# A change to a kernel

A Trainium2 kernel in raw Bass. Each change is traced through the code before it is run; then its result is given, and at the end why.

## The inputs

From the reference program:

~~~python
kernel_name = 'mk_recurrent_d1_jaxref_r8_22ec8c'
~~~

The reference program's inputs, by name, type and shape:

~~~text
L0_attn_x: float32 [4, 1024, 128]
L0_attn_Wqkv: float32 [384, 128]
L0_attn_Wout: float32 [128, 128]
L0_ffn_wqkv: float32 [2, 128, 1536]
L0_ffn_q_scale: float32 [2, 64]
L0_ffn_k_scale: float32 [2, 64]
L0_ffn_wo: float32 [2, 512, 128]
L0_ffn_ln_g: float32 [2, 128]
L0_ffn_ln_b: float32 [2, 128]
L0_ffn_w1: float32 [2, 128, 682]
L0_ffn_b1: float32 [2, 682]
L0_ffn_w2: float32 [2, 341, 128]
L0_ffn_b2: float32 [2, 128]
~~~

## The kernel

This version passes the check below. Parts that the changes do not touch are left out, as marked.

~~~python
from contextlib import ExitStack
import numpy as np
import concourse.bass as bass
from concourse import mybir
from concourse.alu_op_type import AluOpType as ALU
ACT = mybir.ActivationFunctionType
AX_X = mybir.AxisListType.X
F32 = mybir.dt.float32
F32R = mybir.dt.float32r
BF16 = mybir.dt.bfloat16
I32 = mybir.dt.int32
P = 128
BATCH, SEQ, DIM = 4, 1024, 128
TOKENS = BATCH * SEQ
TILES = TOKENS // P
TPB = SEQ // P
CHUNK = 512
CHUNKS = TOKENS // CHUNK
CPB = SEQ // CHUNK
ROW = SEQ + 1
DEPTH = 2
HEADS, HD, WIN = 8, 64, 64
INNER = HEADS * HD
HID = int(DIM * 4 * 2 / 3)
PARTS = [(c, min(P, HID - c)) for c in range(0, HID, P)]
NPART = len(PARTS)
AH, AHD, ABLK = 16, 8, 32
GROUPS, INGRP = 4, 4
BLKS = P // ABLK
VW = AHD + 1
NEG = -1e30
EPS = 1e-5
MAGIC = float(0x5F3759DF)
def live(n, k, count):
    return not isinstance(n, int) or 0 <= n + k < count
def wait(eng, sem, value):
    if not isinstance(value, int) or value > 0:
        eng.wait_ge(sem, value)
def steps(eng, first, start, stop, last, step):
    for n in range(first, start):
        step(n, n % 2)
    with eng.Fori(0, (stop - start) // 2) as it:
        for u in range(2):
            step(it * 2 + (start + u), (start + u) % 2)
    for n in range(stop, last + 1):
        step(n, n % 2)
def pairs(eng, count, body):
    body(0)
    with eng.Fori(1, count) as it:
        body(it)
def build(nc, a, out):
    with ExitStack() as ctx:
        def sb(name, shape, dt=F32):
            return ctx.enter_context(nc.sbuf_tensor(name, shape, dt))
        def sem(name):
            return ctx.enter_context(nc.semaphore(name))
        X = sb("X", [P, TOKENS])
        XS = [sb(f"XS{i}", [P, BATCH * ROW]) for i in range(2)]
        D = sb("D", [P, TOKENS])
        A_OUT = sb("A_OUT", [P, TOKENS])
# ... lines 61 to 72 left out
        raw = sb("raw", [P, 3 * INNER])
        wqkv = sb("wqkv", [P, 2, 3 * INNER], F32R)
# ... lines 75 to 78 left out
        raw1 = sb("raw1", [P, 2 * HID])
        w1 = sb("w1", [P, 2, 2 * HID], F32R)
        w2 = sb("w2", [P, NPART, DIM])
        vecs = sb("vecs", [P, 3])
        b1 = sb("b1", [P, 2 * NPART])
        bias1 = sb("bias1", [P, 2 * NPART])
# ... lines 85 to 98 left out
        V = sb("V", [P, 2, INNER])
        VB = sb("VB", [P, 2, INNER])
# ... lines 101 to 122 left out
        ps = ctx.enter_context(nc.psum_tensor("ps", [P, 8, CHUNK], F32))
# ... lines 124 to 127 left out
        ffn_in = sem("ffn_in")
# ... lines 129 to 136 left out
        wqkv_hi = sem("wqkv_hi")
        wqkv_made = sem("wqkv_made")
        w1_hi = sem("w1_hi")
        w1_made = sem("w1_made")
        bias_mm = sem("bias_mm")
# ... lines 142 to 145 left out
        ln_rstd = sem("ln_rstd")
# ... lines 147 to 149 left out
        xs_dma = sem("xs_dma")
# ... lines 151 to 153 left out
        ffn_a = sem("ffn_a")
# ... lines 155 to 157 left out
        x_new = sem("x_new")
# ... lines 159 to 187 left out
        l_kn = sem("l_kn")
# ... lines 189 to 192 left out
        l_tr = sem("l_tr")
# ... lines 194 to 206 left out
        l_y = sem("l_y")
# ... lines 208 to 212 left out
        block = ctx.enter_context(nc.Block())
        def x_before_local(L):
            return CHUNKS + L * (TILES + CHUNKS)
        def x_before_ffn(L):
            return x_before_local(L) + TILES
        N_CONST = 9
        N_FFN = 3 + NPART
        NEWTON = 12
        def rstd_before(L, j):
            return NEWTON * (1 + L * CHUNKS + j)
        def xs_before_local(L):
            return 32 * (CHUNKS + L * (TILES + CHUNKS))
        def xs_before_ffn(L):
            return xs_before_local(L) + 32 * TILES
        SPLITS_BEFORE_L = [L * TILES for L in range(DEPTH)]
        def shifted(xs, j, width):
            per = SEQ // width
            return xs[:, bass.ds((j // per) * ROW + (j % per) * width, width)]
        def part(t, j, width):
            return t[:, bass.ds(j * width, width)]
        def hd(ap):
            return ap.rearrange("p (h d) -> p h d", h=HEADS)
        @block.sync
        def _(sp):
# ... lines 237 to 243 left out
            def load_attn(L):
                sp.dma_start(raw[:], a["wqkv"][L]).then_inc(attn_in, 16)
                sp.dma_start(scales[:], a["scales"][L]).then_inc(attn_in, 16)
            def load_wo(L):
                sp.dma_start(wo[:], a["wo"][L].rearrange("(c p) n -> p c n", p=P)).then_inc(wo_in, 16)
            def load_ffn(L):
                sp.dma_start(raw1[:], a["w1"][L]).then_inc(ffn_in, 16)
                for c, (u, n) in enumerate(PARTS):
                    sp.dma_start(w2[0:n, c, :], a["w2"][L, u:u + n, :]).then_inc(ffn_in, 16)
                sp.dma_start(vecs[:], a["vecs"][L]).then_inc(ffn_in, 16)
                sp.dma_start(b1[:], a["b1"][L]).then_inc(ffn_in, 16)
            def held(value):
                return value if isinstance(value, int) else sp.snap(value)
            def copy_shifted(xs, j, width, done):
                per = SEQ // width
                col, src, done = held((j // per) * ROW + (j % per) * width), held(j * width), held(done)
                late = held(col + 1)
                sp.wait_ge(x_new, done)
                sp.dma_start(xs[0:64, bass.ds(col, width)], X[0:64, bass.ds(src, width)]).then_inc(xs_dma, 16)
                sp.dma_start(xs[64:P, bass.ds(late, width)], X[64:P, bass.ds(src, width)]).then_inc(xs_dma, 16)
            load_wo(0)
            load_ffn(0)
            sp.wait_ge(awt_made, 1)
            load_attn(0)
            with sp.Fori(0, CHUNKS) as j:
                copy_shifted(XS[0], j, CHUNK, j + 1)
            for L in range(DEPTH):
                if L + 1 < DEPTH:
                    sp.wait_ge(wqkv_made, 1 + L)
                    load_attn(L + 1)
                def back(n, par):
                    nxt = 1 - par
                    base = L * TILES
                    turned, done = held(2 * (base + n + 1)), held(base + n + 1)
                    scored, pv1 = held(2 * (base + n)), held(base + n)
                    if live(n, 0, TILES):
                        sp.wait_ge(l_tre, turned)
                        wait(sp, l_score, scored)
                        sp.dma_start(kT[:, nxt, :, 0:WIN], kT[:, par, :, P:P + WIN]).then_inc(k_prev[nxt], 16)
                        sp.wait_ge(l_ve, done)
                        sp.dma_start(VB[64:P, par, :], V[0:64, par, :]).then_inc(v_prev[par], 16)
                        wait(sp, l_o, pv1)
                        sp.dma_start(VB[0:64, nxt, :], V[64:P, par, :]).then_inc(v_prev[nxt], 16)
                    if live(n, -2, TILES):
                        copy_shifted(XS[1], n - 2, P, x_before_local(L) + n - 1)
                if L == 0:
                    sp.wait_ge(zeros_made, 2)
                    sp.wait_ge(windows_zero, 1)
                    sp.dma_start(kT[:, 0, :, 0:WIN], kT[:, 1, :, P:P + WIN]).then_inc(k_prev[0], 16)
                    sp.dma_start(VB[0:64, 0, :], V[64:P, 1, :]).then_inc(v_prev[0], 16)
                steps(sp, 0, 2, TILES, TILES + 1, back)
                sp.wait_ge(x_new, x_before_ffn(L))
                if L + 1 < DEPTH:
                    load_wo(L + 1)
                    with sp.Fori(0, CHUNKS) as j:
                        copy_shifted(XS[0], j, CHUNK, x_before_ffn(L) + 1 + j)
                    load_ffn(L + 1)
            for half in range(2):
                sp.dma_start(part(x_in, half, TOKENS // 2), part(a["xT"], half, TOKENS // 2)).then_inc(gate_x, 16)
            with sp.Fori(0, CHUNKS) as j:
                col, made = held(j * CHUNK), held(j + 1)
                sp.wait_ge(gate_out, made)
                sp.dma_start(out[:, bass.ds(col, CHUNK)], x_in[:, bass.ds(col, CHUNK)]).then_inc(stored, 16)
            sp.wait_ge(k_prev[0], 16 * (TILES * DEPTH // 2 + 1))
            sp.wait_ge(v_prev[0], 32 * TILES * DEPTH // 2 + 16)
            sp.wait_ge(stored, 16 * CHUNKS)
        @block.tensor
        def _(pe):
            def mm(o, l, r, start=True, stop=True):
                return nc.tensor.matmul(o, l, r, start=start, stop=stop, skip_group_check=True)
            def mm3(o, l_hi, l_lo, r_hi, r_lo):
                mm(o, l_hi, r_hi, True, False)
                mm(o, l_hi, r_lo, False, False)
                return mm(o, l_lo, r_hi, False, True)
            def turn(o, i):
                return nc.tensor.matmul(o, i, ident[:], is_transpose=True, start=True, stop=True,
                                        skip_group_check=True)
            def norm_stats(r, src):
                base = r * CHUNKS
                def step(j, par):
                    if live(j, 0, CHUNKS):
                        wait(pe, ln_centred, (base + j - 1) if not isinstance(j, int) or j > 1 else 0)
                        mm(ps[:, par, :], mean_w[:], src(j)).then_inc(ln_mean, 1)
                    if live(j, -1, CHUNKS):
                        pe.wait_ge(ln_squared, base + j)
                        for k in range(4):
                            last = mm(ps[:, 2, bass.ds((j - 1) * 4 + k, 1)], sq[:, 1 - par, k * P:(k + 1) * P], mean_c[:])
                        last.then_inc(ln_var, 1)
                steps(pe, 0, 2, CHUNKS, CHUNKS, step)
            def norm_bcast(n, par, base, bank):
                pe.wait_ge(ln_diag, base + n + 1)
                mm(ps[:, bank, :], ones[:], diag[:, par, :]).then_inc(ln_bcast, 1)
            pe.wait_ge(const_made, 1)
            pe.wait_ge(lnx_in, 16 * CHUNKS)
            norm_stats(0, lambda j: part(D, j, CHUNK))
            def a_project(j, par):
# ... lines 340 to 345 left out
                if live(j, 2, CHUNKS):
                    wait(pe, x_new, j + 1)
                    norm_bcast(j + 2, par, 0, 4 + par)
            pe.wait_ge(const_in, 16 * N_CONST)
# ... lines 350 to 395 left out
            for L in range(DEPTH):
# ... lines 397 to 401 left out
                def project(c, hi, lo, made):
                    mm3(ps[:, c, :], hi, lo, wqkv[:, 0, c * INNER:(c + 1) * INNER],
                        wqkv[:, 1, c * INNER:(c + 1) * INNER]).then_inc(made, 1)
                def transposed(n, par, src, ready):
                    pe.wait_ge(ready, base + n + 1)
                    for c in range(4):
                        last = turn(ps[:, 3, c * P:(c + 1) * P], src[:, par, c * P:(c + 1) * P])
                    last.then_inc(l_tr, 1)
                def local(n, par):
# ... lines 411 to 442 left out
                    if live(n, 2, TILES):
                        wait(pe, l_kn, base + n + 2)
                        project(1, *now, l_qk)
                    if live(n, 0, TILES):
# ... lines 447 to 454 left out
                    if live(n, -2, TILES):
                        if not live(n, 0, TILES):
                            pe.wait_ge(x_new, x_before_local(L) + n - 2)
                        pe.wait_ge(l_oe, base + n - 1)
                        if live(n, 0, TILES):
# ... lines 460 to 473 left out
                                    vv = (V if w else VB)[:, nxt, h * HD:(h + 1) * HD]
                                    last = mm(ps[64 * grp:64 * grp + 64, 7, s * P + 64 * w:s * P + 64 * w + 64],
                                              vv, pT[:, grp, s * P + 64 * w:s * P + 64 * w + 64])
                        last.then_inc(l_o, 1)
                def live_mask(n):
                    if isinstance(n, int):
                        return min(n % TPB, 1)
                    k = n % TPB
                    return ((k + TPB - 1) // TPB)
                steps(pe, -2, 2, TILES - 2, TILES + 1, local)
                pe.wait_ge(ffn_in, 16 * N_FFN * (L + 1))
                for c in range(2 * NPART):
                    u, n = PARTS[c % NPART]
                    u += (c // NPART) * HID
                    last = mm(ps[0:n, 7, c:c + 1], raw1[:, u:u + n], vecs[:, 1:2])
                last.then_inc(bias_mm, 1)
                pe.wait_ge(xs_dma, xs_before_ffn(L))
                pe.wait_ge(w1_made, 1 + L)
                fb, nb = L * CHUNKS, (1 + L) * CHUNKS
                def ffn(j, par):
                    def up(c):
                        if live(j, 0, CHUNKS):
                            u, n = PARTS[c]
                            for side, off in ((0, HID), (1, 0)):
                                if side == 0:
                                    wait(pe, ffn_gelu, NPART * (fb + j - 1) + c + 1)
                                else:
                                    wait(pe, ffn_hid, NPART * (fb + j - 1) + c + 1)
                                w = slice(off + u, off + u + n)
                                mm3(ps[0:n, 2 + 2 * c + side, :], w1[:, 0, w], w1[:, 1, w], split[:, par, 0, :],
                                    split[:, par, 1, :]).then_inc(ffn_a if side else ffn_g, 1)
                    if live(j, 3, CHUNKS):
                        wait(pe, ln_scaled, fb + j + 2)
                        if live(j, 2, CHUNKS):
                            pe.wait_ge(ln_rstd, rstd_before(L, j + 2) + 1)
                        mm(ps[:, 0, :], mean_w[:], shifted(XS[1], j + 3, CHUNK)).then_inc(ln_mean, 1)
                    if live(j, 0, CHUNKS):
                        pe.wait_ge(ffn_lo, fb + j + 1)
                    up(0)
                    up(1)
                    if live(j, 3, CHUNKS):
                        pe.wait_ge(ln_squared, nb + j + 4)
                        for k in range(4):
                            last = mm(ps[:, 0, k:k + 1], sq[:, 1 - par, k * P:(k + 1) * P], mean_c[:])
                        last.then_inc(ln_var, 1)
                    up(2)
                    if live(j, 2, CHUNKS):
                        if live(j, 3, CHUNKS):
                            pe.wait_ge(ln_rstd, rstd_before(L, j + 3) + 1)
                        norm_bcast(j + 2, par, nb, 0)
                    if live(j, -1, CHUNKS):
                        wait(pe, x_new, (x_before_ffn(L) + j - 1) if not isinstance(j, int) or j > 1 else 0)
                        for c, (u, n) in enumerate(PARTS):
                            pe.wait_ge(ffn_hid, NPART * (fb + j - 1) + c + 1)
                            last = mm(ps[:, 1, :], w2[0:n, c, :], hid[0:n, c, :], c == 0, c == NPART - 1)
                        last.then_inc(ffn_y, 1)
                steps(pe, -3, 3, CHUNKS - 3, CHUNKS, ffn)
        @block.scalar
        def _(act):
            def norm_stats(r):
                base = r * CHUNKS
                def step(j, par):
                    act.wait_ge(ln_centred, base + j + 1)
                    wait(act, ln_var, base + j - 1)
                    nc.scalar.activation(sq[:, par, :], part(D, j, CHUNK), ACT.Square).then_inc(ln_squared, 1)
                steps(act, 0, 2, CHUNKS, CHUNKS - 1, step)
            norm_stats(0)
            def a_project(j, par):
                act.wait_ge(x_new, j + 1)
                wait(act, a_qk_mm, 4 * (j - 1))
                nc.scalar.activation(split[:, par, 0, :], part(X, j, CHUNK), ACT.Copy).then_inc(a_hi, 1)
# ... lines 545 to 570 left out
            for L in range(DEPTH):
                base = L * TILES
                def local(n, par):
                    nxt = 1 - par
                    def square(c):
                        act.wait_ge(l_qk, 2 * (base + n + 2) + c + 1)
                        wait(act, l_norm, base + n + 2)
                        nc.scalar.activation(sq[:, c, :], ps[:, c, :], ACT.Square).then_inc(l_sq, 1)
                    def turned_probs(grp):
                        act.wait_ge(l_pT, 2 * (base + n - 1) + grp + 1)
                        nc.scalar.activation(pT[:, grp, :], ps[:, 6, :], ACT.Copy).then_inc(l_pTe, 1)
                    if live(n, 2, TILES):
                        square(0)
                    if live(n, 0, TILES):
                        act.wait_ge(l_tr, 2 * (base + n) + 1)
                        nc.scalar.activation(qT[:, par, :, :], ps[:, 3, :].rearrange("p (c t) -> p c t", c=4),
                                             ACT.Copy).then_inc(l_tre, 1)
                    if live(n, 0, TILES):
                        act.wait_ge(l_v, base + n + 1)
                        wait(act, l_o, base + n - 1)
                        if live(n, -1, TILES):
                            act.wait_ge(v_prev[nxt], 32 * ((base + n - 1) // 2 + 1))
                        nc.scalar.activation(V[:, par, :], ps[:, 2, :], ACT.Copy).then_inc(l_ve, 1)
                    if live(n, -1, TILES):
                        wait(act, l_o, base + n - 1)
                        turned_probs(0)
                    if live(n, 0, TILES):
                        act.wait_ge(l_tr, 2 * (base + n) + 2)
                        nc.scalar.activation(kT[:, par, :, WIN:WIN + P], ps[:, 3, :].rearrange("p (c t) -> p c t", c=4),
                                             ACT.Copy).then_inc(l_tre, 1)
                    if live(n, 2, TILES):
                        square(1)
                    if live(n, -1, TILES):
                        turned_probs(1)
                    if live(n, -2, TILES):
                        act.wait_ge(l_o, base + n - 1)
                        wait(act, l_y, base + n - 3)
                        nc.scalar.activation(oT[:, par, :], ps[:, 7, :], ACT.Copy).then_inc(l_oe, 1)
                    if live(n, 0, TILES):
                        for grp in range(2):
                            act.wait_ge(l_max, 2 * (base + n) + grp + 1)
                            for s in range(4):
                                nc.scalar.activation(prob[:, par, grp, s * P:(s + 1) * P],
                                                     ps[:, 4 + grp, s * P:(s + 1) * P], ACT.Exp,
                                                     bias=nmax[:, par, grp * 4 + s:grp * 4 + s + 1],
                                                     accum_out=rsum[:, par, grp * 4 + s:grp * 4 + s + 1]).then_inc(l_exp, 1)
                steps(act, -2, 4, TILES - 2, TILES + 1, local)
                fb, nb = L * CHUNKS, (1 + L) * CHUNKS
                def ffn(j, par):
                    if live(j, 3, CHUNKS):
                        act.wait_ge(ln_centred, nb + j + 4)
                        act.wait_ge(ln_var, nb + j + 2)
                        nc.scalar.activation(sq[:, 1 - par, :], part(D, j + 3, CHUNK), ACT.Square).then_inc(ln_squared, 1)
                    if live(j, 0, CHUNKS):
                        for c, (u, n) in enumerate(PARTS):
                            act.wait_ge(ffn_g, NPART * (fb + j) + c + 1)
                            wait(act, ffn_hid, NPART * (fb + j - 1) + c + 1)
                            nc.scalar.activation(gel[c][0:n, :], ps[0:n, 2 + 2 * c, :], ACT.Gelu,
                                                 bias=bias1[0:n, NPART + c:NPART + c + 1]).then_inc(ffn_gelu, 1)
                    if live(j, 2, CHUNKS):
                        act.wait_ge(ln_scaled, fb + j + 3)
                        wait(act, ffn_a, NPART * (fb + j + 1))
                        nc.scalar.activation(split[:, par, 0, :], tA[:], ACT.Copy).then_inc(ffn_hi, 1)
                act.wait_ge(w1_made, 1 + L)
                steps(act, -3, 1, CHUNKS - 3, CHUNKS - 1, ffn)
            def silu(j, par):
                act.wait_ge(x_new, x_before_ffn(DEPTH - 1) + j + 1)
                nc.scalar.activation(part(X, j, CHUNK), part(X, j, CHUNK), ACT.Silu).then_inc(gate_silu, 1)
            steps(act, 0, 0, CHUNKS, CHUNKS - 1, silu)
        @block.vector
        def _(dve):
            v = nc.vector
            def rsqrt(s, t, sem, uses, s_in, low=None):
                links = [0]
                def link(ins):
                    links[0] += 1
                    ins.then_inc(sem, 1)
                    dve.wait_ge(sem, uses * NEWTON + links[0])
# ... lines 649 to 660 left out
            def newt_u(s):
                return newt[:, 1, 0:s.shape[1]]
            def split_into(slot, src, width, made, value):
                hi, lo = split[:, slot, 0, 0:width], split[:, slot, 1, 0:width]
                v.tensor_copy(hi, src).then_inc(split_hi, 1)
                dve.wait_ge(split_hi, value + 1)
                v.tensor_tensor(lo, src, hi.bitcast(F32), ALU.subtract).then_inc(made, 1)
            def norm_stats(r, src):
                base = r * CHUNKS
                def step(j, par):
                    dve.wait_ge(ln_mean, base + j + 1)
                    v.tensor_tensor(part(D, j, CHUNK), src(j), ps[:, par, :], ALU.subtract).then_inc(ln_centred, 1)
                steps(dve, 0, 0, CHUNKS, CHUNKS - 1, step)
            def norm_rstd(r):
                dve.wait_ge(ln_var, (r + 1) * CHUNKS)
                rsqrt(rstd[:], newt[:, 0, :], ln_rstd, r, ps[:, 2, 0:TILES])
            dve.wait_ge(ones_made, 1)
            v.tensor_scalar(mean_c[:], ones[:, 0:1], 1.0 / DIM, None, ALU.mult)
            v.tensor_scalar(mean_w[:], ones[:], 1.0 / DIM, None, ALU.mult).then_inc(const_made, 1)
            def clear_first(xs):
                for b in range(BATCH):
                    last = v.memset(xs[64:P, b * ROW:b * ROW + 1], 0.0)
                last.then_inc(zeros_made, 1)
# ... lines 684 to 686 left out
            dve.wait_ge(const_in, 16 * N_CONST)
            v.tensor_copy(awt[:, 0, :], raw[:, 0:4 * P]).then_inc(awt_hi, 1)
            v.tensor_copy(ident_bf[:], ident[:])
            v.tensor_copy(lmask[:], mask_in[:, 0:2 * CHUNK])
            v.tensor_copy(amask[:], mask_in[:, 2 * CHUNK:2 * CHUNK + P])
            dve.wait_ge(awt_hi, 1)
            v.tensor_tensor(awt[:, 1, :], raw[:, 0:4 * P], awt[:, 0, :].bitcast(F32), ALU.subtract).then_inc(awt_made, 1)
            norm_rstd(0)
            def a_project(j, par):
# ... lines 696 to 702 left out
                if live(j, 1, CHUNKS):
                    dve.wait_ge(ln_bcast, j + 2)
                    v.tensor_tensor(part(X, j + 1, CHUNK), part(D, j + 1, CHUNK), ps[:, 4 + nxt, :],
                                    ALU.mult).then_inc(x_new, 1)
                rotated(0, tA)
                rotated(1, tB)
                if live(j, 1, CHUNKS):
                    dve.wait_ge(a_hi, j + 2)
                    dve.wait_ge(x_new, j + 2)
                    v.tensor_tensor(split[:, nxt, 1, :], part(X, j + 1, CHUNK), split[:, nxt, 0, :].bitcast(F32),
                                    ALU.subtract).then_inc(a_split, 1)
# ... lines 714 to 716 left out
            def a_tile(n, par):
                nxt = 1 - par
                if live(n, 1, TILES):
                    dve.wait_ge(a_score, n + 2)
                    sc = ps[:, 0:4, 0:P].rearrange("p g (h k) -> p g h k", h=INGRP)
                    v.tensor_reduce(amax[:, nxt, :], sc, AX_X, ALU.max).then_inc(a_max, 1)
                    dve.wait_ge(a_max, n + 2)
                    wait(dve, a_pT, n)
# ... lines 725 to 735 left out
                    o = ps[:, 6, 0:AH * VW].rearrange("p (h c) -> p h c", h=AH)
                    v.reciprocal(rinvA[:, par, :], o[:, :, AHD]).then_inc(a_rinv, 1)
                    dve.wait_ge(a_rinv, n + 1)
                    wait(dve, a_oT, n - 1)
                    v.tensor_tensor(oA[:, par, :].rearrange("p (h c) -> p h c", h=AH), o[:, :, 0:AHD],
                                    rinvA[:, par, :].unsqueeze(2).broadcast_to([P, AH, AHD]), ALU.mult).then_inc(a_on, 1)
            steps(dve, -1, 3, TILES - 1, TILES - 1, a_tile)
            dve.wait_ge(a_done, TILES)
            clear_first(XS[1])
            def attn_weights(L):
                dve.wait_ge(attn_in, 32 * (L + 1))
                v.tensor_copy(wqkv[:, 0, :], raw[:]).then_inc(wqkv_hi, 1)
                for i in range(2):
                    sc = scales[:, i, :].unsqueeze(1).broadcast_to([P, TPB, HD])
                    tab, rot = [t.rearrange("p i (n d) -> p i n d", d=HD) for t in (ltab, lrot)]
                    v.tensor_tensor(rot[:, 2 * i], tab[:, 2 * i], sc, ALU.mult)
                    for half in range(2):
                        d, o = slice(32 * half, 32 * half + 32), slice(32 - 32 * half, 64 - 32 * half)
                        last = v.tensor_tensor(rot[:, 2 * i + 1, :, d], tab[:, 2 * i + 1, :, d], sc[:, :, o], ALU.mult)
                dve.wait_ge(wqkv_hi, 1 + L)
                v.tensor_tensor(wqkv[:, 1, :], raw[:], wqkv[:, 0, :].bitcast(F32), ALU.subtract).then_inc(wqkv_made, 1)
            def ffn_weights(L):
                dve.wait_ge(ffn_in, 16 * N_FFN * (L + 1))
                v.tensor_scalar(w1[:, 0, :], raw1[:], vecs[:, 0:1], None, ALU.mult).then_inc(w1_hi, 1)
                dve.wait_ge(bias_mm, 1 + L)
                n_last = PARTS[-1][1]
                full = lambda t: t.rearrange("p (s c) -> p s c", s=2)[:, :, 0:NPART - 1]
                rest = lambda t: t.rearrange("p (s c) -> p s c", s=2)[0:n_last, :, NPART - 1:NPART]
                v.tensor_tensor(full(bias1[:]), full(ps[:, 7, 0:2 * NPART]), full(b1[:]), ALU.add)
                v.tensor_tensor(rest(bias1[:]), rest(ps[:, 7, 0:2 * NPART]), rest(b1[:]), ALU.add)
                dve.wait_ge(w1_hi, 1 + L)
                v.scalar_tensor_tensor(w1[:, 1, :], raw1[:], vecs[:, 0:1], w1[:, 0, :].bitcast(F32), ALU.mult,
                                       ALU.subtract).then_inc(w1_made, 1)
            attn_weights(0)
            for L in range(DEPTH):
                dve.wait_ge(wqkv_made, 1 + L)
                dve.wait_ge(xs_dma, xs_before_local(L))
                base = L * TILES
                def link(m, k, slot=0):
                    y, s, u = nt[:, 0, :], nt[:, 1, :], newt[:, 1, 0:2 * HEADS]
                    if k == 1:
                        dve.wait_ge(l_norm, base + m + 1)
                        ins = v.tensor_scalar(s, s, 1e-24, None, ALU.max)
                    else:
                        dve.wait_ge(l_newton, (base + m) * NEWTON + k - 1)
                    if k == 2:
                        ins = v.tensor_scalar(y.bitcast(I32), s.bitcast(I32), 1, None, ALU.logical_shift_right)
                    elif k == 3:
                        ins = v.tensor_scalar(y.bitcast(I32), y.bitcast(I32), -1.0, MAGIC, ALU.mult, ALU.add)
                    elif k == NEWTON:
                        ins = v.scalar_tensor_tensor(ss[:, slot, :], u, 1.5, y, ALU.add, ALU.mult)
                    elif k > 3 and k % 3 == 1:
                        ins = v.tensor_tensor(u, s, y, ALU.mult)
                    elif k > 3 and k % 3 == 2:
                        ins = v.scalar_tensor_tensor(u, u, -0.5, y, ALU.mult, ALU.mult)
                    elif k > 3:
                        ins = v.scalar_tensor_tensor(y, u, 1.5, y, ALU.add, ALU.mult)
                    ins.then_inc(l_newton, 1)
                def local(n, par):
                    nxt = 1 - par
                    def links(first, last):
                        if live(n, 2, TILES):
                            for k in range(first, last + 1):
                                link(n + 2, k)
                    def maxima(grp):
                        if live(n, 0, TILES):
                            dve.wait_ge(l_score, 2 * (base + n) + grp + 1)
                            v.tensor_reduce(nmax[:, par, 4 * grp:4 * grp + 4],
                                            ps[:, 4 + grp, :].rearrange("p (s k) -> p s k", s=4),
                                            AX_X, ALU.max, negate=True).then_inc(l_max, 1)
                    if live(n, 1, TILES):
                        wait(dve, l_km, base + n + 1)
                        dve.wait_ge(l_newton, (base + n + 2) * NEWTON)
                        v.tensor_tensor(hd(kn[:]), hd(ps[:, 1, :]),
                                        ss[:, nxt, 8:16].unsqueeze(2).broadcast_to([P, HEADS, HD]),
                                        ALU.mult).then_inc(l_kn, 1)
                        wait(dve, l_tr, 2 * (base + n) - 1)
                        dve.wait_ge(l_qm, base + n + 2)
                        v.tensor_tensor(qr[:, nxt, :], tA[:], tB[:], ALU.add).then_inc(l_qr, 1)
                    if live(n, -1, TILES):
                        dve.wait_ge(l_exp, 8 * (base + n))
                        v.reciprocal(rinv[:, nxt, 4:8], rsum[:, nxt, 4:8]).then_inc(l_rinv, 1)
                    if live(n, 2, TILES):
                        pos = ((n + 2) % TPB) * HD
                        dve.wait_ge(l_sq, 2 * (base + n + 2) + 1)
                        wait(dve, l_qr, base + n + 2)
                        v.tensor_tensor(hd(tA[:]), hd(ps[:, 0, :]), row8(0, pos, 0, HD), ALU.mult)
                        v.tensor_tensor(hd(tB[:])[:, :, 0:32], hd(ps[:, 0, :])[:, :, 32:64], row8(1, pos, 0, 32), ALU.mult)
                        v.tensor_tensor(hd(tB[:])[:, :, 32:64], hd(ps[:, 0, :])[:, :, 0:32], row8(1, pos, 32, 32),
                                        ALU.mult).then_inc(l_qm, 1)
                        v.tensor_reduce(nt[:, 1, 0:8], hd(sq[:, 0, :]), AX_X, ALU.add)
                        dve.wait_ge(l_sq, 2 * (base + n + 2) + 2)
                        v.tensor_reduce(nt[:, 1, 8:16], hd(sq[:, 1, :]), AX_X, ALU.add).then_inc(l_norm, 1)
                    links(1, 1)
                    maxima(0)
                    links(2, 2)
                    if live(n, 3, TILES):
                        wait(dve, l_v, base + n + 2)
                        split_into(nxt, shifted(XS[0], n + 3, P), P, l_split, SPLITS_BEFORE_L[L] + n + 3)
                    links(3, 4)
                    maxima(1)
                    links(5, 6)
                    if live(n, -2, TILES):
                        dve.wait_ge(l_y, base + n - 1)
                        x = part(X, n - 2, P)
                        v.tensor_tensor(x, x, ps[:, 3, 0:P], ALU.add).then_inc(x_new, 1)
                    links(7, 8)
                    links(9, 9)
                    if live(n, 0, TILES):
                        dve.wait_ge(l_exp, 8 * (base + n) + 4)
                        v.reciprocal(rinv[:, par, 0:4], rsum[:, par, 0:4]).then_inc(l_rinv, 1)
                    links(10, 11)
                    if live(n, 2, TILES):
                        wait(dve, l_qn, base + n + 1)
                        wait(dve, l_kn, base + n + 1)
                        link(n + 2, NEWTON, par)
                def row8(tab, pos, off, width):
                    return lrot[:, tab, bass.ds(pos + off, width)].unsqueeze(1).broadcast_to([P, HEADS, width])
                steps(dve, -3, 2, TILES - 4, TILES + 1, local)
                ffn_weights(L)
                if L + 1 < DEPTH:
                    attn_weights(L + 1)
                dve.wait_ge(w1_made, 1 + L)
                fb, nb = L * CHUNKS, (1 + L) * CHUNKS
                def ffn(j, par):
                    def hidden(c):
                        if live(j, -1, CHUNKS):
                            u, n = PARTS[c]
                            dve.wait_ge(ffn_gelu, NPART * (fb + j - 1) + c + 1)
                            dve.wait_ge(ffn_a, NPART * (fb + j - 1) + c + 1)
                            v.scalar_tensor_tensor(hid[0:n, c, :], ps[0:n, 3 + 2 * c, :], bias1[0:n, c:c + 1],
                                                   gel[c][0:n, :], ALU.add, ALU.mult).then_inc(ffn_hid, 1)
                    def links(first, last):
                        if live(j, 3, CHUNKS):
                            y, s, u = newt[:, 0, 0:4], newt[:, 0, 4:8], newt[:, 1, 0:4]
                            for k in range(first, last + 1):
                                if k == 1:
                                    dve.wait_ge(ln_var, nb + j + 4)
                                dve.wait_ge(ln_rstd, rstd_before(L, j + 3) + k - 1)
                                if k == 1:
                                    ins = v.tensor_scalar(s, ps[:, 0, 0:4], EPS, None, ALU.add)
                                elif k == 2:
                                    ins = v.tensor_scalar(y.bitcast(I32), s.bitcast(I32), 1, None, ALU.logical_shift_right)
                                elif k == 3:
                                    ins = v.tensor_scalar(y.bitcast(I32), y.bitcast(I32), -1.0, MAGIC, ALU.mult, ALU.add)
                                elif k % 3 == 1:
                                    ins = v.tensor_tensor(u, s, y, ALU.mult)
                                elif k % 3 == 2:
                                    ins = v.scalar_tensor_tensor(u, u, -0.5, y, ALU.mult, ALU.mult)
                                else:
                                    to = rstd[:, bass.ds((j + 3) * 4, 4)] if k == NEWTON else y
                                    ins = v.scalar_tensor_tensor(to, u, 1.5, y, ALU.add, ALU.mult)
                                ins.then_inc(ln_rstd, 1)
                    wait(dve, ffn_y, (fb + j - 1) if live(j, -1, CHUNKS) else 0)
                    hidden(0)
                    if live(j, 3, CHUNKS):
                        dve.wait_ge(ln_mean, nb + j + 4)
                        v.tensor_tensor(part(D, j + 3, CHUNK), shifted(XS[1], j + 3, CHUNK), ps[:, 0, :],
                                        ALU.subtract).then_inc(ln_centred, 1)
                    hidden(1)
                    hidden(2)
                    if live(j, -2, CHUNKS):
                        dve.wait_ge(ffn_y, fb + j - 1)
                        x = part(X, j - 2, CHUNK)
                        v.scalar_tensor_tensor(x, ps[:, 1, :], vecs[:, 2:3], x, ALU.add, ALU.add).then_inc(x_new, 1)
                    links(1, 6)
                    if live(j, 2, CHUNKS):
                        dve.wait_ge(ln_bcast, nb + j + 3)
                        wait(dve, ffn_hi, fb + j + 2)
                        wait(dve, ffn_lo, fb + j + 2)
                        v.tensor_tensor(tA[:], part(D, j + 2, CHUNK), ps[:, 0, :], ALU.mult).then_inc(ln_scaled, 1)
                    links(7, 9)
                    if live(j, 2, CHUNKS):
                        dve.wait_ge(ln_scaled, fb + j + 3)
                        dve.wait_ge(ffn_hi, fb + j + 3)
                        v.tensor_tensor(split[:, par, 1, :], tA[:], split[:, par, 0, :].bitcast(F32),
                                        ALU.subtract).then_inc(ffn_lo, 1)
                    links(10, 12)
                steps(dve, -3, 3, CHUNKS - 3, CHUNKS + 1, ffn)
            dve.wait_ge(gate_x, 32)
            def gate(j, par):
                if live(j, 0, CHUNKS):
                    dve.wait_ge(gate_silu, j + 1)
                    g = part(A_OUT, j, CHUNK)
                    v.tensor_tensor(g, g, part(X, j, CHUNK), ALU.mult).then_inc(gate_mul, 1)
                if live(j, -1, CHUNKS):
                    dve.wait_ge(gate_mul, j)
                    x = part(x_in, j - 1, CHUNK)
                    v.tensor_tensor(x, x, part(A_OUT, j - 1, CHUNK), ALU.add).then_inc(gate_out, 1)
            steps(dve, 0, 2, CHUNKS, CHUNKS, gate)
        @block.gpsimd
        def _(pool):
# ... lines 928 to 930 left out
            g.memset(kT[:, 1, :, P:P + WIN], 0.0).then_inc(windows_zero, 1)
            pool.wait_ge(const_in, 16 * N_CONST)
            for s in range(2):
                last = g.tensor_copy(vexp[:, s, :].rearrange("p (b h c) -> p b h c", h=INGRP, c=VW)[:, :, :, AHD],
                                     pmask[:].unsqueeze(1).broadcast_to([P, BLKS * GROUPS, INGRP]))
            last.then_inc(vones_made, 1)
            def norm_diag(j, slot, used):
                wait(pool, ln_bcast, used)
                g.tensor_tensor(diag[:, slot, :].rearrange("p (k t) -> p k t", k=4),
                                ident[:].unsqueeze(1).broadcast_to([P, 4, P]),
                                rstd[:, bass.ds(j * 4, 4)].unsqueeze(2).broadcast_to([P, 4, P]),
                                ALU.mult).then_inc(ln_diag, 1)
            pool.wait_ge(ln_rstd, NEWTON)
            def a_project(j, par):
                if live(j, 2, CHUNKS):
                    norm_diag(j + 2, par, j + 1)
                if live(j, 0, CHUNKS):
                    for i, (dst, s, t) in enumerate(((qA, tA, tB), (kR, kA, kB))):
                        pool.wait_ge(a_tab, 4 * j + 2 * i + 2)
                        g.tensor_tensor(part(dst, j, CHUNK), s[:], t[:], ALU.add).then_inc(a_rot, 1)
            steps(pool, -2, 0, CHUNKS - 2, CHUNKS - 1, a_project)
            pool.wait_ge(a_rot, 2 * CHUNKS)
            def a_tile(n, par):
                if live(n, 0, TILES):
                    wait(pool, a_score, n - 1)
                    g.tensor_tensor(kexp[:, par, :].rearrange("p (b h k) -> p b h k", b=BLKS, h=INGRP),
                                    part(kR, n, P).rearrange("p (b k) -> p b k", b=BLKS).unsqueeze(2)
# ... lines 958 to 961 left out
            for L in range(DEPTH):
                base = L * TILES
                def row8(tab, pos, off, width):
                    return lrot[:, tab, bass.ds(pos + off, width)].unsqueeze(1).broadcast_to([P, HEADS, width])
                def normalise(m, slot, grp):
                    pool.wait_ge(l_rinv, 2 * (base + m) + grp + 1)
                    p4 = prob[:, slot, grp, :].rearrange("p (s k) -> p s k", s=4)
                    g.tensor_tensor(p4, p4, rinv[:, slot, 4 * grp:4 * grp + 4].unsqueeze(2).broadcast_to([P, 4, P]),
                                    ALU.mult).then_inc(l_prob, 1)
                def local(n, par):
                    nxt = 1 - par
                    if live(n, -1, TILES):
                        normalise(n - 1, nxt, 1)
                    if live(n, 1, TILES):
                        pos = ((n + 1) % TPB) * HD
                        pool.wait_ge(l_qr, base + n + 2)
                        g.tensor_tensor(hd(qr[:, nxt, :]), hd(qr[:, nxt, :]),
                                        ss[:, nxt, 0:8].unsqueeze(2).broadcast_to([P, HEADS, HD]),
                                        ALU.mult).then_inc(l_qn, 1)
                        pool.wait_ge(l_kn, base + n + 2)
                        wait(pool, l_kr, base + n + 1)
                        g.tensor_tensor(hd(kA[:]), hd(kn[:]), row8(2, pos, 0, HD), ALU.mult)
                        g.tensor_tensor(hd(kB[:])[:, :, 0:32], hd(kn[:])[:, :, 32:64], row8(3, pos, 0, 32), ALU.mult)
                        g.tensor_tensor(hd(kB[:])[:, :, 32:64], hd(kn[:])[:, :, 0:32], row8(3, pos, 32, 32),
                                        ALU.mult).then_inc(l_km, 1)
                        pool.wait_ge(l_km, base + n + 2)
                        wait(pool, l_tr, 2 * (base + n))
                        g.tensor_tensor(kr[:, nxt, :], kA[:], kB[:], ALU.add).then_inc(l_kr, 1)
                    if live(n, 0, TILES):
                        normalise(n, par, 0)
                steps(pool, -1, 2, TILES - 2, TILES, local)
                def ffn_norm(j, par):
                    pool.wait_ge(ln_rstd, rstd_before(L, j + 1))
                    norm_diag(j, par, (1 + L) * CHUNKS + j - 1)
                steps(pool, 0, 0, CHUNKS, CHUNKS - 1, ffn_norm)
def shape_constants():
    f = np.float32
    c = {}
    c["ident"] = np.eye(P, dtype=f)
    i = np.arange(P) % WIN
    k = np.arange(2 * WIN)
    ok = np.where(k[None] < WIN, k[None] >= i[:, None], k[None] - WIN <= i[:, None])
    first = ok & ~((np.arange(P)[:, None] < WIN) & (k[None] < WIN))
    local = [np.tile(np.where(m, 0, NEG), (1, 4)) for m in (first, ok)]
    i, k = np.arange(P) % ABLK, np.arange(ABLK)
    c["masks"] = np.concatenate(local + [np.tile(np.where(k[None] <= i[:, None], 0, NEG), (1, INGRP))], 1).astype(f)
    p = np.arange(P)
    c["hmask"] = (p[:, None] // AHD % INGRP == np.arange(INGRP)[None]).astype(f)
    c["pmask"] = (p[:, None] // ABLK == np.arange(INGRP)[None]).astype(f)
    inv = (f(1.0) / f(10000.0) ** (np.arange(0, AHD, 2, dtype=f) / f(AHD))).astype(f)
    t = (np.arange(SEQ, dtype=f)[None] * inv[p % (AHD // 2)][:, None]).astype(f)
    sign = np.where(p % AHD < AHD // 2, -1, 1).astype(f)[:, None]
    c["arot"] = np.stack([np.cos(t), np.sin(t) * sign], 1).astype(f)
    half = np.arange(0, HD, 2, dtype=f)
    inv = (f(1.0) / f(10000.0) ** (half / f(HD))).astype(f)
    t = np.arange(SEQ, dtype=f)
    fr = (t[:, None] * inv[None]).astype(f)
    b = ((half + f(0.4 * HD)) / f(1.4 * HD)).astype(f)
    power = ((t - SEQ // 2) / f(WIN // 2)).astype(f)
    sc = (b[None] ** power[:, None]).astype(f)
    two = lambda x: np.concatenate([x, x], -1)
    cos, sin, sc = two(np.cos(fr)), np.concatenate([-np.sin(fr), np.sin(fr)], -1), two(sc)
    tabs = np.stack([cos * sc * 8, sin * sc * 8, cos / sc, sin / sc]).astype(f)
    c["ltab"] = np.ascontiguousarray(tabs.reshape(4, TPB, P, HD).transpose(2, 0, 1, 3).reshape(P, 4, TPB * HD))
    return c
def kernel(L0_attn_x, L0_attn_Wqkv, L0_attn_Wout, L0_ffn_wqkv, L0_ffn_q_scale, L0_ffn_k_scale, L0_ffn_wo,
# ... lines 1028 to 1050 left out
    ins = {n: nc.dram_tensor(f"in_{n}", x.shape, mybir.dt.from_np(x.dtype), kind="ExternalInput").ap()
           for n, x in arrays.items()}
    out = nc.dram_tensor("out_T", (DIM, TOKENS), F32, kind="ExternalOutput").ap()
# ... lines 1054 to 1057 left out
~~~

## The check

Each version is built for the chip and then run in the instruction-level simulator with its race detector on. The run must end, and the outputs must be finite and agree with the reference within bounds. A version can fail by a data race, a semaphore race, a deadlock, NaN or inf, wrong values, a read of memory that it has not written, or a refusal by the build. The simulator fills memory that was never written with NaN and refuses most reads of bytes that still belong to an earlier tile. The race detector takes semaphore waits and drains, with what follows from them, as order. Queue order serves between TensorE's matmuls and transposes, except in the row-tile case below; on another engine it does not order a compute instruction's write after an earlier compute instruction's read, whatever the distance. It also counts as data races, when nothing orders them, two engines on one PSUM bank and 32-partition quadrant, reads included; two matmuls from different row tiles of one tiling mode into one bank and quadrant; and two Pool instructions in which different Q7 cores both read or both write the same 16 partitions, the cores being counted from each operand's start partition. A wait on an engine's compute instruction covers its earlier compute instructions. Most reads of SBUF or PSUM bytes last written under another tensor's name are refused, padding included.

## Change 1, to the kernel above

~~~diff
--- before.py
+++ after.py
@@ -17,6 +17,7 @@
 CHUNK = 512
 CHUNKS = TOKENS // CHUNK
 CPB = SEQ // CHUNK
+TPC = CHUNK // P
 ROW = SEQ + 1
 DEPTH = 2
 HEADS, HD, WIN = 8, 64, 64
@@ -48,6 +49,12 @@
     body(0)
     with eng.Fori(1, count) as it:
         body(it)
+def handover(local, ffn, end=(None,) * 3):
+    for k in range(3):
+        if end[k]:
+            end[k]()
+        ffn(k - 3, (k - 3) % 2)
+        local(TILES - 1 + k, (TILES - 1 + k) % 2)
 def build(nc, a, out):
     with ExitStack() as ctx:
         def sb(name, shape, dt=F32):
@@ -276,6 +283,9 @@
                     base = L * TILES
                     turned, done = held(2 * (base + n + 1)), held(base + n + 1)
                     scored, pv1 = held(2 * (base + n)), held(base + n)
+                    copied = held(xs_before_local(L) + 32 * (n - 2))
+                    if live(n, -3, TILES):
+                        sp.wait_ge(xs_dma, copied)
                     if live(n, 0, TILES):
                         sp.wait_ge(l_tre, turned)
                         wait(sp, l_score, scored)
@@ -291,8 +301,9 @@
                     sp.wait_ge(windows_zero, 1)
                     sp.dma_start(kT[:, 0, :, 0:WIN], kT[:, 1, :, P:P + WIN]).then_inc(k_prev[0], 16)
                     sp.dma_start(VB[0:64, 0, :], V[64:P, 1, :]).then_inc(v_prev[0], 16)
-                steps(sp, 0, 2, TILES, TILES + 1, back)
+                steps(sp, 0, 4, TILES, TILES + 1, back)
                 sp.wait_ge(x_new, x_before_ffn(L))
+                sp.wait_ge(xs_dma, xs_before_ffn(L))
                 if L + 1 < DEPTH:
                     load_wo(L + 1)
                     with sp.Fori(0, CHUNKS) as j:
@@ -480,16 +491,16 @@
                         return min(n % TPB, 1)
                     k = n % TPB
                     return ((k + TPB - 1) // TPB)
-                steps(pe, -2, 2, TILES - 2, TILES + 1, local)
-                pe.wait_ge(ffn_in, 16 * N_FFN * (L + 1))
-                for c in range(2 * NPART):
-                    u, n = PARTS[c % NPART]
-                    u += (c // NPART) * HID
-                    last = mm(ps[0:n, 7, c:c + 1], raw1[:, u:u + n], vecs[:, 1:2])
-                last.then_inc(bias_mm, 1)
-                pe.wait_ge(xs_dma, xs_before_ffn(L))
-                pe.wait_ge(w1_made, 1 + L)
+                steps(pe, -2, 2, TILES - 2, TILES - 2, local)
                 fb, nb = L * CHUNKS, (1 + L) * CHUNKS
+                def bias():
+                    pe.wait_ge(ffn_in, 16 * N_FFN * (L + 1))
+                    pe.wait_ge(l_kn, base + TILES)
+                    for c in range(2 * NPART):
+                        u, n = PARTS[c % NPART]
+                        u += (c // NPART) * HID
+                        last = mm(ps[0:n, 1, c:c + 1], raw1[:, u:u + n], vecs[:, 1:2])
+                    last.then_inc(bias_mm, 1)
                 def ffn(j, par):
                     def up(c):
                         if live(j, 0, CHUNKS):
@@ -503,11 +514,13 @@
                                 mm3(ps[0:n, 2 + 2 * c + side, :], w1[:, 0, w], w1[:, 1, w], split[:, par, 0, :],
                                     split[:, par, 1, :]).then_inc(ffn_a if side else ffn_g, 1)
                     if live(j, 3, CHUNKS):
+                        pe.wait_ge(xs_dma, xs_before_local(L) + 32 * TPC * (j + 4))
                         wait(pe, ln_scaled, fb + j + 2)
                         if live(j, 2, CHUNKS):
                             pe.wait_ge(ln_rstd, rstd_before(L, j + 2) + 1)
                         mm(ps[:, 0, :], mean_w[:], shifted(XS[1], j + 3, CHUNK)).then_inc(ln_mean, 1)
                     if live(j, 0, CHUNKS):
+                        pe.wait_ge(w1_made, 1 + L)
                         pe.wait_ge(ffn_lo, fb + j + 1)
                     up(0)
                     up(1)
@@ -527,7 +540,9 @@
                             pe.wait_ge(ffn_hid, NPART * (fb + j - 1) + c + 1)
                             last = mm(ps[:, 1, :], w2[0:n, c, :], hid[0:n, c, :], c == 0, c == NPART - 1)
                         last.then_inc(ffn_y, 1)
-                steps(pe, -3, 3, CHUNKS - 3, CHUNKS, ffn)
+                handover(local, ffn, (bias, None, None))
+                pe.wait_ge(x_new, x_before_ffn(L))
+                steps(pe, 0, 3, CHUNKS - 3, CHUNKS, ffn)
         @block.scalar
         def _(act):
             def norm_stats(r):
@@ -614,7 +629,7 @@
                                                      ps[:, 4 + grp, s * P:(s + 1) * P], ACT.Exp,
                                                      bias=nmax[:, par, grp * 4 + s:grp * 4 + s + 1],
                                                      accum_out=rsum[:, par, grp * 4 + s:grp * 4 + s + 1]).then_inc(l_exp, 1)
-                steps(act, -2, 4, TILES - 2, TILES + 1, local)
+                steps(act, -2, 4, TILES - 2, TILES - 2, local)
                 fb, nb = L * CHUNKS, (1 + L) * CHUNKS
                 def ffn(j, par):
                     if live(j, 3, CHUNKS):
@@ -631,8 +646,9 @@
                         act.wait_ge(ln_scaled, fb + j + 3)
                         wait(act, ffn_a, NPART * (fb + j + 1))
                         nc.scalar.activation(split[:, par, 0, :], tA[:], ACT.Copy).then_inc(ffn_hi, 1)
+                handover(local, ffn)
                 act.wait_ge(w1_made, 1 + L)
-                steps(act, -3, 1, CHUNKS - 3, CHUNKS - 1, ffn)
+                steps(act, 0, 1, CHUNKS - 3, CHUNKS - 1, ffn)
             def silu(j, par):
                 act.wait_ge(x_new, x_before_ffn(DEPTH - 1) + j + 1)
                 nc.scalar.activation(part(X, j, CHUNK), part(X, j, CHUNK), ACT.Silu).then_inc(gate_silu, 1)
@@ -742,16 +758,17 @@
             steps(dve, -1, 3, TILES - 1, TILES - 1, a_tile)
             dve.wait_ge(a_done, TILES)
             clear_first(XS[1])
-            def attn_weights(L):
+            def attn_tables(L):
                 dve.wait_ge(attn_in, 32 * (L + 1))
-                v.tensor_copy(wqkv[:, 0, :], raw[:]).then_inc(wqkv_hi, 1)
                 for i in range(2):
                     sc = scales[:, i, :].unsqueeze(1).broadcast_to([P, TPB, HD])
                     tab, rot = [t.rearrange("p i (n d) -> p i n d", d=HD) for t in (ltab, lrot)]
                     v.tensor_tensor(rot[:, 2 * i], tab[:, 2 * i], sc, ALU.mult)
                     for half in range(2):
                         d, o = slice(32 * half, 32 * half + 32), slice(32 - 32 * half, 64 - 32 * half)
-                        last = v.tensor_tensor(rot[:, 2 * i + 1, :, d], tab[:, 2 * i + 1, :, d], sc[:, :, o], ALU.mult)
+                        v.tensor_tensor(rot[:, 2 * i + 1, :, d], tab[:, 2 * i + 1, :, d], sc[:, :, o], ALU.mult)
+            def attn_weights(L):
+                v.tensor_copy(wqkv[:, 0, :], raw[:]).then_inc(wqkv_hi, 1)
                 dve.wait_ge(wqkv_hi, 1 + L)
                 v.tensor_tensor(wqkv[:, 1, :], raw[:], wqkv[:, 0, :].bitcast(F32), ALU.subtract).then_inc(wqkv_made, 1)
             def ffn_weights(L):
@@ -761,11 +778,12 @@
                 n_last = PARTS[-1][1]
                 full = lambda t: t.rearrange("p (s c) -> p s c", s=2)[:, :, 0:NPART - 1]
                 rest = lambda t: t.rearrange("p (s c) -> p s c", s=2)[0:n_last, :, NPART - 1:NPART]
-                v.tensor_tensor(full(bias1[:]), full(ps[:, 7, 0:2 * NPART]), full(b1[:]), ALU.add)
-                v.tensor_tensor(rest(bias1[:]), rest(ps[:, 7, 0:2 * NPART]), rest(b1[:]), ALU.add)
+                v.tensor_tensor(full(bias1[:]), full(ps[:, 1, 0:2 * NPART]), full(b1[:]), ALU.add)
+                v.tensor_tensor(rest(bias1[:]), rest(ps[:, 1, 0:2 * NPART]), rest(b1[:]), ALU.add)
                 dve.wait_ge(w1_hi, 1 + L)
                 v.scalar_tensor_tensor(w1[:, 1, :], raw1[:], vecs[:, 0:1], w1[:, 0, :].bitcast(F32), ALU.mult,
                                        ALU.subtract).then_inc(w1_made, 1)
+            attn_tables(0)
             attn_weights(0)
             for L in range(DEPTH):
                 dve.wait_ge(wqkv_made, 1 + L)
@@ -851,11 +869,7 @@
                         link(n + 2, NEWTON, par)
                 def row8(tab, pos, off, width):
                     return lrot[:, tab, bass.ds(pos + off, width)].unsqueeze(1).broadcast_to([P, HEADS, width])
-                steps(dve, -3, 2, TILES - 4, TILES + 1, local)
-                ffn_weights(L)
-                if L + 1 < DEPTH:
-                    attn_weights(L + 1)
-                dve.wait_ge(w1_made, 1 + L)
+                steps(dve, -3, 2, TILES - 4, TILES - 2, local)
                 fb, nb = L * CHUNKS, (1 + L) * CHUNKS
                 def ffn(j, par):
                     def hidden(c):
@@ -911,7 +925,16 @@
                         v.tensor_tensor(split[:, par, 1, :], tA[:], split[:, par, 0, :].bitcast(F32),
                                         ALU.subtract).then_inc(ffn_lo, 1)
                     links(10, 12)
-                steps(dve, -3, 3, CHUNKS - 3, CHUNKS + 1, ffn)
+                handover(local, ffn, (None, None, lambda: ffn_weights(L)))
+                dve.wait_ge(w1_made, 1 + L)
+                steps(dve, 0, 3, CHUNKS - 3, CHUNKS - 3, ffn)
+                if L + 1 < DEPTH:
+                    attn_tables(L + 1)
+                ffn(CHUNKS - 2, 0)
+                if L + 1 < DEPTH:
+                    attn_weights(L + 1)
+                for j in range(CHUNKS - 1, CHUNKS + 2):
+                    ffn(j, j % 2)
             dve.wait_ge(gate_x, 32)
             def gate(j, par):
                 if live(j, 0, CHUNKS):
@@ -989,11 +1012,14 @@
                         g.tensor_tensor(kr[:, nxt, :], kA[:], kB[:], ALU.add).then_inc(l_kr, 1)
                     if live(n, 0, TILES):
                         normalise(n, par, 0)
-                steps(pool, -1, 2, TILES - 2, TILES, local)
                 def ffn_norm(j, par):
-                    pool.wait_ge(ln_rstd, rstd_before(L, j + 1))
-                    norm_diag(j, par, (1 + L) * CHUNKS + j - 1)
-                steps(pool, 0, 0, CHUNKS, CHUNKS - 1, ffn_norm)
+                    if live(j, 2, CHUNKS):
+                        pool.wait_ge(l_tr, 2 * (base + TILES))
+                        pool.wait_ge(ln_rstd, rstd_before(L, j + 3))
+                        norm_diag(j + 2, par, (1 + L) * CHUNKS + j + 1)
+                steps(pool, -1, 2, TILES - 2, TILES - 2, local)
+                handover(local, ffn_norm)
+                steps(pool, 0, 0, CHUNKS - 2, CHUNKS - 3, ffn_norm)
 def shape_constants():
     f = np.float32
     c = {}
~~~

### Trace

1. Hunks in order.
- `TPC = 4`; `handover` runs `end[k]`, `ffn(k-3)`, `local(31+k)` for k = 0..2 (TILES 32).
- SP `back`: new wait on `xs_dma` at `xs_before_local(L) + 32*(n-2)`; peel 0..3; wait for `xs_before_ffn(L)` before the XS[0] copies.
- PE: `local` to 30, `bias` in bank 1 instead of 7, per-chunk `xs_dma` wait, `w1_made` wait moved into j >= 0, handover, then a wait on `x_new`.
- ACT: handover, `w1_made` wait after it.
- DVE: `attn_tables` split from `attn_weights`; bias read from bank 1; `ffn_weights` after `local(32)`; tables before `ffn(6)`, weights after it.
- Pool: `ffn_norm` shifted by two, with an added `l_tr` wait.

2. Trip counts. PE `steps(-2,2,30,30)` covers -2..30, then the handover covers 31, 32, 33. DVE `steps(-3,2,28,30)` and ACT `steps(-2,4,30,30)` do the same. Pool reaches 33, where no branch is live. For ffn, PE runs -3..-1, then `steps(0,3,5,8)`: 0..2, loop 3..4, then 5..8. ACT runs 0, loop 1..4, 5..7. DVE runs 0..2, loop 3..4, 5, then 6 and 7..9. Pool runs -3 (nothing), -2 and -1 giving diag 0 and 1, then loop 0..5 giving diag 2..7. Parities follow j%2: `(k-3)%2` gives 1, 0, 1. No trip is lost or doubled.

3. Can the chunk wait on `xs_dma` be met by the wrong DMAs? PE at j = -3 waits for base+128, four tiles of two DMAs at 16. SP at n copies tile n-2 after waiting for `32*(n-2)`, so n = 6 (tile 4) waits for 128 first. Only one tile's pair is ever in flight, and each wait takes the full pair, which meets the Trainium skill's DMA page warning about DMAs sharing a semaphore. Tile 0 has no wait, but it needs `x_new`, which DVE raises after `dve.wait_ge(xs_dma, xs_before_local(L))`. The last PE wait, j = 4, is base+1024 = `xs_before_ffn(L)`; SP waits for that value before XS[0] copies begin. Column check: chunk 0 reads columns 0..511; tile 4 writes lower rows from 512 and upper rows from 513. Disjoint.

4. Is bank 0 or 1 still read when `bias` and `ffn(-3)` write? Last users are tile 31: `square(0)`, `square(1)`, the tA/tB products and `kn`. The `kn` product raises `l_kn` to base+32 after waiting for the newton chain, which follows `l_norm` and both `l_sq` values. `pe.wait_ge(l_kn, base + TILES)` therefore covers every ACT and DVE read of both banks. Projections into banks 0 and 1 serve tile n+2, so none remains after n = 29. Handover `local` works in banks 2..7 as far as printed; some PE lines of `local` are left out.

5. Bank 0 within the early ffn steps. The mean is read for `ln_centred`; the variance comes after `ln_squared`, which follows it. At -2 the next mean waits for `rstd_before(L,0)+1`, DVE's read of the variance. The broadcast waits for `rstd_before(L,1)+1`, and the next mean for `ln_scaled`. Each reuse has its wait. Bank 1 bias columns are read before `w1_made`, while the next bank 1 write is at j = 1, behind `ffn_hid` and the j = 0 `w1_made` wait.

6. Deadlock at the first handover trip? PE `ffn(-3)` needs DVE `ffn(-3)` centred and ACT's square. Each follows its own `local(30)`. `bias` needs DVE `local(30)`, whose scores and exps belong to tile 30; PE's score lines are left out, but ACT and DVE consume them in `local(30)` alongside `l_tr` of tile 30. `l_kn` for tile 31 needs `l_km` of tile 30, from Pool `local(29)`. DVE links need `ln_var` nb+1, which PE issues before `local(31)`. No cycle shows.

7. Second and third trips. At -2, PE's broadcast needs diag 0: Pool `ffn_norm(-2)` needs `l_tr` at 2*(base+32), from PE `local(31)`, already issued, and `rstd_before(L,1)`, finished by DVE `ffn(-3)`. Pool first passes `normalise(31,0)`, fed by DVE `local(31)`. DVE's link 1 of chunk 1 precedes its `ln_bcast` wait, so PE's rstd wait is met. At -1, diag 1 needs Pool `local(32)`, whose `l_rinv` comes from DVE `local(32)`, and rstd of chunk 1 from `ffn(-2)`. `ffn_weights` needs `ffn_in` and `bias_mm`, long done. PE `local(33)` needs `x_new` of tile 30, from DVE `local(32)`. Each wait looks backward in that order.

8. Shared SBUF during the overlap. `sq` slot 0 is rewritten by ACT after `ln_centred`, which covers DVE's earlier reductions. `newt` u is free: tile 31's chain was awaited in `local(30)` through `l_newton`. tA is rewritten at -2 after the `ln_rstd` waits, which cover the `qr` add. `split` slot 0 is rewritten by ACT after `local(31)` waited for `l_v` base+32, covering the projections of tile 31; DVE's low part follows `ffn_hi`. Pool writes `diag` after `l_tr`, so tile 31's transposes have read `qr` and `kr`, should storage be shared; those declarations are left out.

9. Banks 2..7 at j = 0. On L = 0 the ffn_gelu and ffn_hid waits vanish. PE's new `x_new` wait at `x_before_ffn(L)` covers DVE's last read of bank 3, and `l_oe` covers ACT's read of bank 7 and, being ACT's last reading step, the V, exp and pT copies before it. DVE's maxima precede `x_new`. Closed.

10. Tables and weights. `attn_tables(1)` rewrites `lrot` after `ffn(5)`. Pool's last reads, for tile 31, precede its diags, and DVE has waited `ln_bcast`. DVE's own reads precede awaited semaphores. `attn_weights(1)` has no `attn_in` wait of its own, but `attn_tables(1)` waited for 64 on the same engine. `load_attn(1)` overwrites `raw` and `scales` after `wqkv_made` 1, which follows the tables of layer 0. The next layer's `dve.wait_ge(wqkv_made, 1 + L)` covers the table writes; Pool meets them through `l_qr`. ACT's Gelu reads `bias1` after `w1_made`; DVE waits for it too.

11. Weighing. No printed line leaves an access open. The riskiest new access is the bank 0/1 write ahead of `local(31)`, closed by `pe.wait_ge(l_kn, base + TILES)`; next is the early XS[1] read, closed by PE's chunk wait on `xs_dma` together with SP's `sp.wait_ge(xs_dma, copied)`. What remains is storage sharing in unseen declarations. The forecast is that the version will pass.

Verdict before the run: it passes the check (chance of passing: 83 in 100).

### Result

The version passed the check.

## Why change 1 passed

A near version failed with a data race:

~~~text
PsumBankConflict: PSUM bank conflict (core 0): DVE READ(ps) and the earlier PE WRITE(ps) both use PSUM bank 3, partitions 0-31, and nothing orders them: the earlier instruction is PE instruction #3662 and engine DVE is only synchronized with PE instructions through #3655.
Prior Instruction I-1752 :  PE Matmult out=[dt.float32@ps_set+1536:[[4096, 128], [1, 512]]] in=[dt.float32r@split_set:[[2048, 128], [1, 512]], dt.float32r@w1_set+682:[[1364, 128], [1, 128]]] start_tensor_calc=False stop_tensor_calc=True tile_size=(128, 128) tile_position=(0, 0)  update:S[ffn_a]++1
[cut]
~~~

From that version to this one (the hunks that bear on the fault; 4 others are left out):

~~~diff
--- before.py
+++ after.py
@@ -541,4 +542,5 @@
                         last.then_inc(ffn_y, 1)
                 handover(local, ffn, (bias, None, None))
+                pe.wait_ge(x_new, x_before_ffn(L))
                 steps(pe, 0, 3, CHUNKS - 3, CHUNKS, ffn)
         @block.scalar
~~~

The easiest place to break is the seam at PE `ffn(0)`. Its `up(c)` writes banks 2 to 7 while layer-local work may still use them, and its `ffn_gelu` and `ffn_hid` waits give no protection there: they count only ffn work, and at j = 0 of the first layer their values are not positive, so `wait` emits nothing.

The near version lacked `pe.wait_ge(x_new, x_before_ffn(L))` after `handover(local, ffn, (bias, None, None))`. Its message names a DVE read of bank 3 against a PE matmul whose output is `ps_set+1536`, with `update:S[ffn_a]++1`: the `side == 1`, `c == 0` product of `up(0)`, since 2 + 2*0 + 1 = 3. The DVE read is likely the residual add `v.tensor_tensor(x, x, ps[:, 3, 0:P], ALU.add)`, the last bank 3 reader in `local`; the message does not print it.

The rule, stated by the check and by the Trainium skill's PSUM page, is that two engines on one bank and quadrant must be ordered, reads included. The added line waits for the count that the last tile's residual add raises, so that read has completed before `up(0)`. In the old code `pe.wait_ge(w1_made, 1 + L)` stood before all of `ffn`, and DVE raised it after its whole `local`.

The SP hunks add `xs_dma` waits; this message does not test them.

On a chip. No chip run of this version is shown, and a pass in the simulator leaves that open.

The trace in hindsight. The forecast was right. Step 9 decided it: it names `x_new` at `x_before_ffn(L)` as covering "DVE's last read of bank 3", which is the pair class in the near version's message. Step 3 recounts: four tiles of two DMAs at 16 make 128, eight chunks make 1024. Step 2's trip counts recount as well.

Step 4 rested partly on left-out lines of PE `local`, step 6 on the unprinted score lines, and step 8 on unseen declarations; the pass settles these for the simulator only.

To carry over. When the tail of one phase is interleaved with the head of the next and a phase-wide wait such as `w1_made` moves, check for each PSUM bank the new phase writes that a wait still covers the old phase's last reader on every other engine.
